# A change to a kernel

A Trainium2 kernel in raw Bass. Each change is traced through the code before it is run; then its result is given, and at the end why.

## The reference

~~~python
import numpy as np
import jax
import jax.numpy as jnp
def _softmax(x, axis=-1):
    return jax.nn.softmax(x, axis=axis)
def _gelu(x):
    return jax.nn.gelu(x, approximate=True)
def _silu(x):
    return jax.nn.silu(x)
def _sigmoid(x):
    return jax.nn.sigmoid(x)
def _layernorm(x, axis=-1, eps=1e-05):
    m = jnp.mean(x, axis=axis, keepdims=True)
    v = jnp.var(x, axis=axis, keepdims=True)
    return (x - m) / jnp.sqrt(v + eps)
def _scatter_add(tgt, idx, src, axis=0):
    return tgt.at[idx].add(src)
def _segment_sum(src, seg, n):
    return jax.ops.segment_sum(src, seg, n)
kernel_name = 'mk_rec_standalone_d1_rec_r8_47feda'
def setup_inputs(seed: int=0):
    np.random.seed(seed)
    _w = jnp.asarray
    def _rec_inputs():
        import jax
        import jax.numpy as jnp
        _rk = jax.random.key(seed)
        r_x = jax.random.bernoulli(jax.random.fold_in(_rk, 1), 0.0003262, (512, 12288)).astype(jnp.float32)
        return r_x
    r_x = _rec_inputs()
    def _L0_rec_setup():
        import jax, jax.numpy as jnp
        import numpy as np
        B = 256
        IN_DIM = 12288
        H1 = 256
        H2 = 32
        key = jax.random.key(seed)
        ks = jax.random.split(key, 7)
        x = (jax.random.uniform(ks[0], (B, IN_DIM), dtype=jnp.float32) < 32.0 / IN_DIM).astype(jnp.float32)
        s1 = 1.0 / np.sqrt(IN_DIM)
        s2 = 1.0 / np.sqrt(H1)
        s3 = 1.0 / np.sqrt(H2)
        return {'x': x, 'W1': jax.random.normal(ks[1], (H1, IN_DIM), dtype=jnp.float32) * s1, 'b1': jax.random.normal(ks[2], (H1,), dtype=jnp.float32) * s1, 'W2': jax.random.normal(ks[3], (H2, H1), dtype=jnp.float32) * s2, 'b2': jax.random.normal(ks[4], (H2,), dtype=jnp.float32) * s2, 'Wout': jax.random.normal(ks[5], (1, H2), dtype=jnp.float32) * s3, 'bout': jax.random.normal(ks[6], (1,), dtype=jnp.float32) * s3}
    _L0_rec_all = _L0_rec_setup()
    _L0_rec_in = {k: v for k, v in _L0_rec_all.items() if k in ('W1', 'b1', 'W2', 'b2', 'Wout', 'bout')}
    del _L0_rec_all
    return {'r_x': r_x, 'L0_rec_W1': _L0_rec_in['W1'], 'L0_rec_b1': _L0_rec_in['b1'], 'L0_rec_W2': _L0_rec_in['W2'], 'L0_rec_b2': _L0_rec_in['b2'], 'L0_rec_Wout': _L0_rec_in['Wout'], 'L0_rec_bout': _L0_rec_in['bout']}
def reference(r_x, L0_rec_W1, L0_rec_b1, L0_rec_W2, L0_rec_b2, L0_rec_Wout, L0_rec_bout):
    import jax
    import jax.numpy as jnp
    def _L0_rec_ref(x, W1, b1, W2, b2, Wout, bout):
        import jax, jax.numpy as jnp
        import numpy as np
        B = 256
        IN_DIM = 12288
        H1 = 256
        H2 = 32
        h1 = jax.nn.relu(jnp.dot(x, W1.T) + b1)
        h2 = jax.nn.relu(jnp.dot(h1, W2.T) + b2)
        out = jnp.dot(h2, Wout.T) + bout
        return out
    y = _L0_rec_ref(r_x, L0_rec_W1, L0_rec_b1, L0_rec_W2, L0_rec_b2, L0_rec_Wout, L0_rec_bout)
    return y
_drawn_inputs = setup_inputs
def setup_inputs(seed=0):
    import zlib
    import numpy as np
    out = dict(_drawn_inputs(seed))
    spreads = {}
    factors = {'L0_rec_b1': 4.287}
    for name, (base, spread) in spreads.items():
        noise = np.random.default_rng([zlib.crc32(name.encode()), seed]).standard_normal(out[name].shape)
        drawn = base * np.exp(spread * noise) if base else spread * noise
        out[name] = jnp.asarray(drawn.astype(out[name].dtype))
    for name, factor in factors.items():
        out[name] = (out[name] * factor).astype(out[name].dtype)
    return out
~~~

## The kernel

This version passes the check below.

~~~python
from contextlib import ExitStack
import concourse.bass as bass
from concourse import mybir
P = 128
NB = 512
T = 4
RING = 4
F32 = mybir.dt.float32
F32R = mybir.dt.float32r
BF16 = mybir.dt.bfloat16
U16 = mybir.dt.uint16
I32 = mybir.dt.int32
ACT = mybir.ActivationFunctionType
ALU = mybir.AluOpType
AX_X = mybir.AxisListType.X
def bass_three_layer_mlp(nc: bass.Bass, x, w1, b1, w2, b2, wout, bout, out):
    chunks = x.shape[0]
    h1_halves = w1.shape[2] // T // P
    h2_dim = w2.shape[2]
    H1 = h1_halves * P
    rounds = chunks // RING
    n_small = 5
    with ExitStack() as ctx:
        def sb(name, shape, dt=F32):
            return ctx.enter_context(nc.sbuf_tensor(name, shape, dt))
        def psum(name, shape):
            return ctx.enter_context(nc.psum_tensor(name, shape, F32))
        def sem(name):
            return ctx.enter_context(nc.semaphore(name))
        x_raw = sb("x_raw", [P, RING, T * NB])
        w_raw = sb("w_raw", [P, RING, T * H1])
        x_r = sb("x_r", [P, RING, T * NB], F32R)
        w_hi = sb("w_hi", [P, RING, T * H1], F32R)
        w_lo = sb("w_lo", [P, RING, T * H1], F32R)
        low_copy = sb("low_copy", [P, RING, T * NB], BF16)
        low_sums = sb("low_sums", [P, chunks])
        low_sum = sb("low_sum", [P, 1])
        ones = sb("ones", [P, 1])
        inexact = sb("inexact", [1, 1])
        zeros = sb("zeros", [P, NB], BF16)
        b1_sb = sb("b1_sb", [P, h1_halves])
        w2_sb = sb("w2_sb", [P, h1_halves, h2_dim])
        b2_sb = sb("b2_sb", [h2_dim, 1])
        wout_sb = sb("wout_sb", [h2_dim, 1])
        bout_sb = sb("bout_sb", [1, 1])
        h1 = sb("h1", [P, h1_halves, NB])
        h2 = sb("h2", [h2_dim, NB])
        y = sb("y", [1, NB])
        h1_ps = psum("h1_ps", [P, h1_halves, NB])
        h2_ps = psum("h2_ps", [h2_dim, NB])
        y_ps = psum("y_ps", [1, NB])
        inexact_ps = psum("inexact_ps", [1, 1])
        x_landed = [sem(f"x_landed{s}") for s in range(RING)]
        w_landed = [sem(f"w_landed{s}") for s in range(RING)]
        small_landed = sem("small_landed")
        zeros_set = sem("zeros_set")
        ones_set = sem("ones_set")
        x_rounded = sem("x_rounded")
        x_checked = sem("x_checked")
        w_hi_ready = sem("w_hi_ready")
        w_lo_ready = sem("w_lo_ready")
        slots_free = sem("slots_free")
        half_summed = [sem("half_summed0"), slots_free]
        h1_ready = [sem(f"h1_ready{m}") for m in range(h1_halves)]
        h2_summed = sem("h2_summed")
        h2_ready = sem("h2_ready")
        y_summed = sem("y_summed")
        y_ready = sem("y_ready")
        low_summed = sem("low_summed")
        inexact_summed = sem("inexact_summed")
        inexact_ready = sem("inexact_ready")
        out_stored = sem("out_stored")
        gx_landed = [sem(f"gx_landed{s}") for s in range(RING)]
        gw_landed = [sem(f"gw_landed{s}") for s in range(RING)]
        g_used = sem("g_used")
        block = ctx.enter_context(nc.Block())
        def inexact_flag(eng):
            eng.wait_ge(inexact_ready, 1)
            return eng.value_load(inexact[0:1, 0:1].bitcast(I32))
        @block.sync
        def _(sp):
            def load(c, s, x_sems, w_sems):
                sp.dma_start(w_raw[:, s, :], w1[c]).then_inc(w_sems[s], 16)
                sp.dma_start(x_raw[:, s, :], x[c]).then_inc(x_sems[s], 16)
            def store_y(n):
                sp.wait_ge(y_ready, n)
                sp.dma_start(out, y[:]).then_inc(out_stored, 16)
                sp.wait_ge(out_stored, 16 * n)
            for s in range(RING):
                load(s, s, x_landed, w_landed)
            for dst, src in ((b1_sb, b1), (w2_sb, w2), (b2_sb, b2), (wout_sb, wout), (bout_sb, bout)):
                sp.dma_start(dst[:], src).then_inc(small_landed, 16)
            with sp.Fori(0, rounds - 1) as r:
                for s in range(RING):
                    done = r * RING + (s + 1)
                    sp.wait_ge(w_lo_ready, done)
                    sp.wait_ge(x_rounded, done)
                    sp.wait_ge(x_checked, done)
                    load(r * RING + (s + RING), s, x_landed, w_landed)
            store_y(1)
            with sp.If(inexact_flag(sp) != 0):
                for s in range(RING):
                    load(s, s, gx_landed, gw_landed)
                with sp.Fori(0, rounds - 1) as r:
                    for s in range(RING):
                        sp.wait_ge(g_used, r * RING + (s + 1))
                        load(r * RING + (s + RING), s, gx_landed, gw_landed)
                store_y(2)
        @block.tensor
        def _(pe):
            def open_sums():
                for m in range(h1_halves):
                    last = nc.tensor.matmul(h1_ps[:, m, :], zeros[:, 0:P], zeros[:], start=True, stop=False,
                                            skip_group_check=True)
                return last
            def later_layers(n):
                for m in range(h1_halves):
                    pe.wait_ge(h1_ready[m], n)
                    last = nc.tensor.matmul(h2_ps[:], w2_sb[:, m, :], h1[:, m, :],
                                            start=(m == 0), stop=(m == h1_halves - 1))
                last.then_inc(h2_summed, 1)
                pe.wait_ge(h2_ready, n)
                nc.tensor.matmul(y_ps[:], wout_sb[:], h2[:], start=True, stop=True).then_inc(y_summed, 1)
            pe.wait_ge(zeros_set, 1)
            open_sums().then_inc(slots_free, RING)
            with pe.Fori(0, rounds) as r:
                for s in range(RING):
                    c = r * RING + (s + 1)
                    pe.wait_ge(w_lo_ready, c)
                    pe.wait_ge(x_rounded, c)
                    for m in range(h1_halves):
                        for t in range(T):
                            for w in (w_hi, w_lo):
                                last = nc.tensor.matmul(
                                    h1_ps[:, m, :], w[:, s, t * H1 + m * P:t * H1 + (m + 1) * P],
                                    x_r[:, s, t * NB:(t + 1) * NB], start=False, stop=False,
                                    skip_group_check=True)
                        last.then_inc(half_summed[m], 1)
            pe.wait_ge(small_landed, 16 * n_small)
            later_layers(1)
            pe.wait_ge(low_summed, 1)
            pe.wait_ge(ones_set, 1)
            nc.tensor.matmul(inexact_ps[:], low_sum[:], ones[:], start=True, stop=True).then_inc(inexact_summed, 1)
            with pe.If(inexact_flag(pe) != 0):
                open_sums()
                with pe.Fori(0, rounds) as r:
                    for s in range(RING):
                        pe.wait_ge(gw_landed[s], (r + 1) * 16)
                        pe.wait_ge(gx_landed[s], (r + 1) * 16)
                        for m in range(h1_halves):
                            for t in range(T):
                                last = nc.tensor.matmul(
                                    h1_ps[:, m, :], w_raw[:, s, t * H1 + m * P:t * H1 + (m + 1) * P],
                                    x_raw[:, s, t * NB:(t + 1) * NB], start=False, stop=False,
                                    skip_group_check=True)
                            last.then_inc(half_summed[m] if m < h1_halves - 1 else g_used, 1)
                later_layers(2)
        @block.vector
        def _(dve):
            nc.vector.memset(zeros[:], 0.0).then_inc(zeros_set, 1)
            nc.vector.memset(ones[:], 1.0).then_inc(ones_set, 1)
            with dve.Fori(0, rounds) as r:
                for s in range(RING):
                    c = r * RING + (s + 1)
                    dve.wait_ge(x_landed[s], (r + 1) * 16)
                    dve.wait_ge(slots_free, c)
                    nc.vector.tensor_copy(x_r[:, s, :], x_raw[:, s, :]).then_inc(x_rounded, 1)
                    dve.wait_ge(w_hi_ready, c)
                    nc.vector.tensor_tensor(w_lo[:, s, :], w_raw[:, s, :], w_hi[:, s, :].bitcast(F32),
                                            ALU.subtract).then_inc(w_lo_ready, 1)
            dve.wait_ge(x_checked, chunks)
            nc.vector.tensor_reduce(low_sum[:], low_sums[:], AX_X, ALU.add).then_inc(low_summed, 1)
            dve.wait_ge(inexact_summed, 1)
            nc.vector.tensor_copy(inexact[:], inexact_ps[:]).then_inc(inexact_ready, 1)
        @block.scalar
        def _(act):
            def biases_and_relus(n, halves_done):
                for m in range(h1_halves):
                    act.wait_ge(*halves_done[m])
                    nc.scalar.activation(h1[:, m, :], h1_ps[:, m, :], ACT.Relu,
                                         bias=b1_sb[:, m:m + 1]).then_inc(h1_ready[m], 1)
                act.wait_ge(h2_summed, n)
                nc.scalar.activation(h2[:], h2_ps[:], ACT.Relu, bias=b2_sb[:]).then_inc(h2_ready, 1)
                act.wait_ge(y_summed, n)
                if n > 1:
                    act.wait_ge(out_stored, 16 * (n - 1))
                nc.scalar.activation(y[:], y_ps[:], ACT.Identity, bias=bout_sb[:]).then_inc(y_ready, 1)
            act.wait_ge(small_landed, 16 * n_small)
            with act.Fori(0, rounds) as r:
                for s in range(RING):
                    c = r * RING + (s + 1)
                    act.wait_ge(w_landed[s], (r + 1) * 16)
                    act.wait_ge(slots_free, c)
                    nc.scalar.activation(w_hi[:, s, :], w_raw[:, s, :], ACT.Copy).then_inc(w_hi_ready, 1)
                    act.wait_ge(x_landed[s], (r + 1) * 16)
                    low = x_raw[:, s, :].bitcast(U16).rearrange("p (n h) -> p n h", h=2)[:, :, 0]
                    nc.scalar.activation(low_copy[:, s, :], low, ACT.Copy,
                                         accum_out=low_sums[:, bass.ds(r * RING + s, 1)]).then_inc(x_checked, 1)
            biases_and_relus(1, [(half_summed[0], chunks), (half_summed[1], RING + chunks)])
            with act.If(inexact_flag(act) != 0):
                biases_and_relus(2, [(half_summed[0], 2 * chunks), (g_used, chunks)])
def kernel(r_x, L0_rec_W1, L0_rec_b1, L0_rec_W2, L0_rec_b2, L0_rec_Wout, L0_rec_bout):
    import numpy as np
    import concourse.bacc as bacc
    from concourse.bass_utils import run_bass_kernel_spmd as run
    def chunked(a):
        rows, K = a.shape
        return np.ascontiguousarray(a.reshape(rows, K // (P * T), P, T).transpose(1, 2, 3, 0)).reshape(
            K // (P * T), P, T * rows)
    def halves(a):
        rows, H1 = a.shape
        return np.ascontiguousarray(a.reshape(rows, H1 // P, P).transpose(2, 1, 0))
    r_x, W1, b1, W2, b2, Wout, bout = (
        np.asarray(a) for a in (r_x, L0_rec_W1, L0_rec_b1, L0_rec_W2, L0_rec_b2, L0_rec_Wout, L0_rec_bout))
    arrays = {
        "x": chunked(r_x),
        "w1": chunked(W1),
        "b1": np.ascontiguousarray(b1.reshape(-1, P).T),
        "w2": halves(W2),
        "b2": b2.reshape(-1, 1),
        "wout": np.ascontiguousarray(Wout.T),
        "bout": bout.reshape(1, 1),
    }
    nc = bacc.Bacc("TRN2", target_bir_lowering=False, num_devices=1)
    args = [nc.dram_tensor(n, a.shape, mybir.dt.from_np(a.dtype), kind="ExternalInput").ap() for n, a in arrays.items()]
    out = nc.dram_tensor("out", (1, r_x.shape[0]), F32, kind="ExternalOutput").ap()
    bass_three_layer_mlp(nc, *args, out)
    r = run(nc, [arrays], core_ids=[0])
    return r.results[0]["out"].reshape(-1, 1)
~~~

## The check

Each version is built for the chip and then run in the instruction-level simulator with its race detector on. The run must end, and the outputs must be finite and agree with the reference within bounds. A version can fail by a data race, a semaphore race, a deadlock, NaN or inf, wrong values, a read of memory that it has not written, or a refusal by the build. The simulator fills memory that was never written with NaN and refuses most reads of bytes that still belong to an earlier tile.

## Change 1, to the kernel above

~~~diff
--- before.py
+++ after.py
@@ -5,6 +5,7 @@
 NB = 512
 T = 4
 RING = 4
+ENDS = [2, 1, 1]
 F32 = mybir.dt.float32
 F32R = mybir.dt.float32r
 BF16 = mybir.dt.bfloat16
@@ -15,11 +16,33 @@
 AX_X = mybir.AxisListType.X
 def bass_three_layer_mlp(nc: bass.Bass, x, w1, b1, w2, b2, wout, bout, out):
     chunks = x.shape[0]
-    h1_halves = w1.shape[2] // T // P
-    h2_dim = w2.shape[2]
-    H1 = h1_halves * P
+    halves = w1.shape[2] // T // P
+    H1 = halves * P
+    H2 = w2.shape[2]
+    HE = H2 + 1
+    blocks = NB // P
+    LEFT = NB // 2
     rounds = chunks // RING
+    tiles = chunks * T
     n_small = 5
+    checks = chunks + 2 * (len(ENDS) - 1)
+    FIRST, LAST = (0, 0), (rounds - 1, RING - 1)
+    FIRST_ROUND = [(0, s) for s in range(RING)]
+    def is_chunk(r, s, *places):
+        return isinstance(r, int) and (r, s) in places
+    def x_parts(r, s):
+        sizes = ENDS[::-1] if is_chunk(r, s, FIRST) else ENDS if is_chunk(r, s, LAST) else [T]
+        return [(sum(sizes[:i]), n) for i, n in enumerate(sizes)]
+    def tiles_before(r, s):
+        return r * (RING * T) + s * T
+    def over_chunks(eng, step):
+        for s in range(RING):
+            step(0, s)
+        with eng.Fori(1, rounds - 1) as r:
+            for s in range(RING):
+                step(r, s)
+        for s in range(RING):
+            step(rounds - 1, s)
     with ExitStack() as ctx:
         def sb(name, shape, dt=F32):
             return ctx.enter_context(nc.sbuf_tensor(name, shape, dt))
@@ -33,172 +56,224 @@
         w_hi = sb("w_hi", [P, RING, T * H1], F32R)
         w_lo = sb("w_lo", [P, RING, T * H1], F32R)
         low_copy = sb("low_copy", [P, RING, T * NB], BF16)
-        low_sums = sb("low_sums", [P, chunks])
+        low_sums = sb("low_sums", [P, checks])
         low_sum = sb("low_sum", [P, 1])
-        ones = sb("ones", [P, 1])
         inexact = sb("inexact", [1, 1])
         zeros = sb("zeros", [P, NB], BF16)
-        b1_sb = sb("b1_sb", [P, h1_halves])
-        w2_sb = sb("w2_sb", [P, h1_halves, h2_dim])
-        b2_sb = sb("b2_sb", [h2_dim, 1])
-        wout_sb = sb("wout_sb", [h2_dim, 1])
-        bout_sb = sb("bout_sb", [1, 1])
-        h1 = sb("h1", [P, h1_halves, NB])
-        h2 = sb("h2", [h2_dim, NB])
-        y = sb("y", [1, NB])
-        h1_ps = psum("h1_ps", [P, h1_halves, NB])
-        h2_ps = psum("h2_ps", [h2_dim, NB])
-        y_ps = psum("y_ps", [1, NB])
+        ones = sb("ones", [P, P])
+        table_warm = sb("table_warm", [P, 1])
+        b1_sb = sb("b1_sb", [P, halves])
+        w2_sb = sb("w2_sb", [P, halves, HE])
+        b2_sb = sb("b2_sb", [1, blocks, HE])
+        wout_sb = sb("wout_sb", [P, blocks, HE])
+        h1 = sb("h1", [P, halves, NB])
+        products = sb("products", [P, blocks, HE])
+        y = sb("y", [P, blocks])
+        h1_ps = psum("h1_ps", [P, halves, NB])
+        h2_ps = psum("h2_ps", [P, blocks, HE])
         inexact_ps = psum("inexact_ps", [1, 1])
         x_landed = [sem(f"x_landed{s}") for s in range(RING)]
         w_landed = [sem(f"w_landed{s}") for s in range(RING)]
+        first_part_landed = [sem(f"first_part_landed{i}") for i in range(len(ENDS) - 1)]
+        last_part_landed = [sem(f"last_part_landed{i}") for i in range(len(ENDS) - 1)]
         small_landed = sem("small_landed")
         zeros_set = sem("zeros_set")
         ones_set = sem("ones_set")
+        frames_set = sem("frames_set")
         x_rounded = sem("x_rounded")
-        x_checked = sem("x_checked")
         w_hi_ready = sem("w_hi_ready")
         w_lo_ready = sem("w_lo_ready")
-        slots_free = sem("slots_free")
-        half_summed = [sem("half_summed0"), slots_free]
-        h1_ready = [sem(f"h1_ready{m}") for m in range(h1_halves)]
+        x_checked = sem("x_checked")
+        tiles_summed = [sem(f"tiles_summed{m}") for m in range(halves)]
+        h1_left_ready = sem("h1_left_ready")
+        h1_right_ready = sem("h1_right_ready")
         h2_summed = sem("h2_summed")
-        h2_ready = sem("h2_ready")
-        y_summed = sem("y_summed")
+        products_ready = sem("products_ready")
         y_ready = sem("y_ready")
+        out_stored = sem("out_stored")
         low_summed = sem("low_summed")
         inexact_summed = sem("inexact_summed")
         inexact_ready = sem("inexact_ready")
-        out_stored = sem("out_stored")
+        wout_spread = sem("wout_spread")
         gx_landed = [sem(f"gx_landed{s}") for s in range(RING)]
         gw_landed = [sem(f"gw_landed{s}") for s in range(RING)]
-        g_used = sem("g_used")
+        g_tiles_summed = [sem(f"g_tiles_summed{m}") for m in range(halves)]
         block = ctx.enter_context(nc.Block())
+        def x_part_landed(r, s, i):
+            if i == len(x_parts(r, s)) - 1:
+                return x_landed[s], (r + 1) * 16
+            return (first_part_landed if is_chunk(r, s, FIRST) else last_part_landed)[i], 16
         def inexact_flag(eng):
             eng.wait_ge(inexact_ready, 1)
             return eng.value_load(inexact[0:1, 0:1].bitcast(I32))
+        def half(tensor, s, t, m):
+            return tensor[:, s, t * H1 + m * P:t * H1 + (m + 1) * P]
         @block.sync
         def _(sp):
-            def load(c, s, x_sems, w_sems):
-                sp.dma_start(w_raw[:, s, :], w1[c]).then_inc(w_sems[s], 16)
-                sp.dma_start(x_raw[:, s, :], x[c]).then_inc(x_sems[s], 16)
+            def load(r, s):
+                if not is_chunk(r, s, *FIRST_ROUND):
+                    sp.wait_ge(w_lo_ready, tiles_before(r - 1, s + 1))
+                    sp.wait_ge(x_rounded, tiles_before(r - 1, s + 1))
+                    sp.wait_ge(x_checked, tiles_before(r - 1, s + 1))
+                c = r * RING + s
+                sp.dma_start(w_raw[:, s, :], w1[c]).then_inc(w_landed[s], 16)
+                for i, (t, n) in enumerate(x_parts(r, s)):
+                    cols = slice(t * NB, (t + n) * NB)
+                    sp.dma_start(x_raw[:, s, cols], x[c][:, cols]).then_inc(x_part_landed(r, s, i)[0], 16)
+                if is_chunk(r, s, (0, RING - 1)):
+                    load_small()
+            def load_small():
+                sp.wait_ge(frames_set, 3)
+                sp.dma_start(b1_sb[:], b1).then_inc(small_landed, 16)
+                sp.dma_start(w2_sb[:, :, 0:H2], w2).then_inc(small_landed, 16)
+                sp.dma_start(b2_sb[:, :, 0:H2], b2.unsqueeze(1).broadcast_to([1, blocks, H2])).then_inc(small_landed, 16)
+                sp.dma_start(wout_sb[:, 0, 0:H2], wout.broadcast_to([P, H2])).then_inc(small_landed, 16)
+                sp.dma_start(wout_sb[:, 0, H2:HE], bout.broadcast_to([P, 1])).then_inc(small_landed, 16)
             def store_y(n):
                 sp.wait_ge(y_ready, n)
                 sp.dma_start(out, y[:]).then_inc(out_stored, 16)
                 sp.wait_ge(out_stored, 16 * n)
-            for s in range(RING):
-                load(s, s, x_landed, w_landed)
-            for dst, src in ((b1_sb, b1), (w2_sb, w2), (b2_sb, b2), (wout_sb, wout), (bout_sb, bout)):
-                sp.dma_start(dst[:], src).then_inc(small_landed, 16)
-            with sp.Fori(0, rounds - 1) as r:
-                for s in range(RING):
-                    done = r * RING + (s + 1)
-                    sp.wait_ge(w_lo_ready, done)
-                    sp.wait_ge(x_rounded, done)
-                    sp.wait_ge(x_checked, done)
-                    load(r * RING + (s + RING), s, x_landed, w_landed)
+            over_chunks(sp, load)
             store_y(1)
             with sp.If(inexact_flag(sp) != 0):
                 for s in range(RING):
-                    load(s, s, gx_landed, gw_landed)
-                with sp.Fori(0, rounds - 1) as r:
+                    sp.dma_start(w_raw[:, s, :], w1[s]).then_inc(gw_landed[s], 16)
+                    sp.dma_start(x_raw[:, s, :], x[s]).then_inc(gx_landed[s], 16)
+                with sp.Fori(1, rounds) as r:
                     for s in range(RING):
-                        sp.wait_ge(g_used, r * RING + (s + 1))
-                        load(r * RING + (s + RING), s, gx_landed, gw_landed)
+                        sp.wait_ge(g_tiles_summed[halves - 1], tiles_before(r - 1, s + 1))
+                        sp.dma_start(w_raw[:, s, :], w1[r * RING + s]).then_inc(gw_landed[s], 16)
+                        sp.dma_start(x_raw[:, s, :], x[r * RING + s]).then_inc(gx_landed[s], 16)
                 store_y(2)
         @block.tensor
         def _(pe):
             def open_sums():
-                for m in range(h1_halves):
-                    last = nc.tensor.matmul(h1_ps[:, m, :], zeros[:, 0:P], zeros[:], start=True, stop=False,
-                                            skip_group_check=True)
-                return last
-            def later_layers(n):
-                for m in range(h1_halves):
-                    pe.wait_ge(h1_ready[m], n)
-                    last = nc.tensor.matmul(h2_ps[:], w2_sb[:, m, :], h1[:, m, :],
-                                            start=(m == 0), stop=(m == h1_halves - 1))
+                for m in range(halves):
+                    nc.tensor.matmul(h1_ps[:, m, :], zeros[:, 0:P], zeros[:], start=True, stop=False,
+                                     skip_group_check=True)
+            def multiply(r, s):
+                before = tiles_before(r, s)
+                for t0, n in x_parts(r, s):
+                    if t0 == 0:
+                        pe.wait_ge(w_lo_ready, before + T)
+                    pe.wait_ge(x_rounded, before + (t0 + n))
+                    for m in range(halves):
+                        for t in range(t0, t0 + n):
+                            for w in (w_lo, w_hi):
+                                last = nc.tensor.matmul(h1_ps[:, m, :], half(w, s, t, m),
+                                                        x_r[:, s, t * NB:(t + 1) * NB], start=False, stop=False,
+                                                        skip_group_check=True)
+                        last.then_inc(tiles_summed[m], n)
+            def second_layer(n):
+                nc.tensor.matmul(h2_ps[:], ones[0:1, :], b2_sb[:], start=True, stop=False, skip_group_check=True)
+                for m in range(halves):
+                    for j in range(blocks):
+                        if j == 0:
+                            pe.wait_ge(h1_left_ready, halves * (n - 1) + m + 1)
+                        if j == LEFT // P:
+                            pe.wait_ge(h1_right_ready, halves * (n - 1) + m + 1)
+                        last = nc.tensor.matmul(h2_ps[:, j, :], h1[:, m, j * P:(j + 1) * P], w2_sb[:, m, :],
+                                                start=False, stop=(m == halves - 1), skip_group_check=True)
                 last.then_inc(h2_summed, 1)
-                pe.wait_ge(h2_ready, n)
-                nc.tensor.matmul(y_ps[:], wout_sb[:], h2[:], start=True, stop=True).then_inc(y_summed, 1)
             pe.wait_ge(zeros_set, 1)
-            open_sums().then_inc(slots_free, RING)
-            with pe.Fori(0, rounds) as r:
-                for s in range(RING):
-                    c = r * RING + (s + 1)
-                    pe.wait_ge(w_lo_ready, c)
-                    pe.wait_ge(x_rounded, c)
-                    for m in range(h1_halves):
-                        for t in range(T):
-                            for w in (w_hi, w_lo):
-                                last = nc.tensor.matmul(
-                                    h1_ps[:, m, :], w[:, s, t * H1 + m * P:t * H1 + (m + 1) * P],
-                                    x_r[:, s, t * NB:(t + 1) * NB], start=False, stop=False,
-                                    skip_group_check=True)
-                        last.then_inc(half_summed[m], 1)
+            open_sums()
+            over_chunks(pe, multiply)
             pe.wait_ge(small_landed, 16 * n_small)
-            later_layers(1)
+            pe.wait_ge(ones_set, 1)
+            second_layer(1)
             pe.wait_ge(low_summed, 1)
-            pe.wait_ge(ones_set, 1)
-            nc.tensor.matmul(inexact_ps[:], low_sum[:], ones[:], start=True, stop=True).then_inc(inexact_summed, 1)
+            nc.tensor.matmul(inexact_ps[:], low_sum[:], ones[:, 0:1], start=True, stop=True).then_inc(inexact_summed, 1)
             with pe.If(inexact_flag(pe) != 0):
                 open_sums()
                 with pe.Fori(0, rounds) as r:
                     for s in range(RING):
                         pe.wait_ge(gw_landed[s], (r + 1) * 16)
                         pe.wait_ge(gx_landed[s], (r + 1) * 16)
-                        for m in range(h1_halves):
+                        for m in range(halves):
                             for t in range(T):
-                                last = nc.tensor.matmul(
-                                    h1_ps[:, m, :], w_raw[:, s, t * H1 + m * P:t * H1 + (m + 1) * P],
-                                    x_raw[:, s, t * NB:(t + 1) * NB], start=False, stop=False,
-                                    skip_group_check=True)
-                            last.then_inc(half_summed[m] if m < h1_halves - 1 else g_used, 1)
-                later_layers(2)
+                                last = nc.tensor.matmul(h1_ps[:, m, :], half(w_raw, s, t, m),
+                                                        x_raw[:, s, t * NB:(t + 1) * NB], start=False, stop=False,
+                                                        skip_group_check=True)
+                            last.then_inc(g_tiles_summed[m], T)
+                pe.wait_ge(products_ready, 1)
+                second_layer(2)
         @block.vector
         def _(dve):
             nc.vector.memset(zeros[:], 0.0).then_inc(zeros_set, 1)
             nc.vector.memset(ones[:], 1.0).then_inc(ones_set, 1)
-            with dve.Fori(0, rounds) as r:
-                for s in range(RING):
-                    c = r * RING + (s + 1)
-                    dve.wait_ge(x_landed[s], (r + 1) * 16)
-                    dve.wait_ge(slots_free, c)
-                    nc.vector.tensor_copy(x_r[:, s, :], x_raw[:, s, :]).then_inc(x_rounded, 1)
-                    dve.wait_ge(w_hi_ready, c)
-                    nc.vector.tensor_tensor(w_lo[:, s, :], w_raw[:, s, :], w_hi[:, s, :].bitcast(F32),
-                                            ALU.subtract).then_inc(w_lo_ready, 1)
-            dve.wait_ge(x_checked, chunks)
+            nc.vector.memset(w2_sb[:], 0.0).then_inc(frames_set, 1)
+            nc.vector.memset(b2_sb[:], 1.0).then_inc(frames_set, 1)
+            nc.vector.memset(wout_sb[:], 0.0).then_inc(frames_set, 1)
+            def round_x_and_split_w(r, s):
+                before = tiles_before(r, s)
+                if not is_chunk(r, s, *FIRST_ROUND):
+                    dve.wait_ge(tiles_summed[halves - 1], tiles_before(r - 1, s + 1))
+                if is_chunk(r, s, FIRST, LAST):
+                    split_w(before, s)
+                for i, (t, n) in enumerate(x_parts(r, s)):
+                    dve.wait_ge(*x_part_landed(r, s, i))
+                    cols = slice(t * NB, (t + n) * NB)
+                    nc.vector.tensor_copy(x_r[:, s, cols], x_raw[:, s, cols]).then_inc(x_rounded, n)
+                if not is_chunk(r, s, FIRST, LAST):
+                    split_w(before, s)
+            def split_w(before, s):
+                dve.wait_ge(w_hi_ready, before + T)
+                nc.vector.tensor_tensor(w_lo[:, s, :], w_raw[:, s, :], w_hi[:, s, :].bitcast(F32),
+                                        ALU.subtract).then_inc(w_lo_ready, T)
+            def right_half_and_last_layer(n, summed):
+                for m in range(halves):
+                    dve.wait_ge(summed[m], tiles)
+                    nc.vector.tensor_scalar(h1[:, m, LEFT:NB], h1_ps[:, m, LEFT:NB], b1_sb[:, m:m + 1], 0.0,
+                                            ALU.add, ALU.max).then_inc(h1_right_ready, 1)
+                dve.wait_ge(h2_summed, n)
+                nc.vector.scalar_tensor_tensor(products[:], h2_ps[:], 0.0, wout_sb[:], ALU.max,
+                                               ALU.mult).then_inc(products_ready, 1)
+                dve.wait_ge(products_ready, n)
+                if n > 1:
+                    dve.wait_ge(out_stored, 16 * (n - 1))
+                nc.vector.tensor_reduce(y[:], products[:], AX_X, ALU.add).then_inc(y_ready, 1)
+            def spread_wout():
+                for j in range(1, blocks):
+                    last = nc.vector.tensor_copy(wout_sb[:, j, :], wout_sb[:, 0, :])
+                last.then_inc(wout_spread, 1)
+            over_chunks(dve, round_x_and_split_w)
+            dve.wait_ge(small_landed, 16 * n_small)
+            spread_wout()
+            dve.wait_ge(wout_spread, 1)
+            right_half_and_last_layer(1, tiles_summed)
+            dve.wait_ge(x_checked, tiles)
             nc.vector.tensor_reduce(low_sum[:], low_sums[:], AX_X, ALU.add).then_inc(low_summed, 1)
             dve.wait_ge(inexact_summed, 1)
             nc.vector.tensor_copy(inexact[:], inexact_ps[:]).then_inc(inexact_ready, 1)
+            with dve.If(inexact_flag(dve) != 0):
+                right_half_and_last_layer(2, g_tiles_summed)
         @block.scalar
         def _(act):
-            def biases_and_relus(n, halves_done):
-                for m in range(h1_halves):
-                    act.wait_ge(*halves_done[m])
-                    nc.scalar.activation(h1[:, m, :], h1_ps[:, m, :], ACT.Relu,
-                                         bias=b1_sb[:, m:m + 1]).then_inc(h1_ready[m], 1)
-                act.wait_ge(h2_summed, n)
-                nc.scalar.activation(h2[:], h2_ps[:], ACT.Relu, bias=b2_sb[:]).then_inc(h2_ready, 1)
-                act.wait_ge(y_summed, n)
-                if n > 1:
-                    act.wait_ge(out_stored, 16 * (n - 1))
-                nc.scalar.activation(y[:], y_ps[:], ACT.Identity, bias=bout_sb[:]).then_inc(y_ready, 1)
+            act.wait_ge(zeros_set, 1)
+            nc.scalar.activation(table_warm[:], zeros[:, 0:1], ACT.Relu)
+            def top_of_w_and_check_x(r, s):
+                before = tiles_before(r, s)
+                if not is_chunk(r, s, *FIRST_ROUND):
+                    act.wait_ge(tiles_summed[halves - 1], tiles_before(r - 1, s + 1))
+                act.wait_ge(w_landed[s], (r + 1) * 16)
+                nc.scalar.activation(w_hi[:, s, :], w_raw[:, s, :], ACT.Copy).then_inc(w_hi_ready, T)
+                low = x_raw[:, s, :].bitcast(U16).rearrange("p (n h) -> p n h", h=2)[:, :, 0]
+                for i, (t, n) in enumerate(x_parts(r, s)):
+                    act.wait_ge(*x_part_landed(r, s, i))
+                    cols = slice(t * NB, (t + n) * NB)
+                    at = i if is_chunk(r, s, FIRST) else r * RING + (s + len(ENDS) - 1 + i)
+                    nc.scalar.activation(low_copy[:, s, cols], low[:, cols], ACT.Copy,
+                                         accum_out=low_sums[:, bass.ds(at, 1)]).then_inc(x_checked, n)
+            def left_half(summed):
+                for m in range(halves):
+                    act.wait_ge(summed[m], tiles)
+                    nc.scalar.activation(h1[:, m, 0:LEFT], h1_ps[:, m, 0:LEFT], ACT.Relu,
+                                         bias=b1_sb[:, m:m + 1]).then_inc(h1_left_ready, 1)
+            over_chunks(act, top_of_w_and_check_x)
             act.wait_ge(small_landed, 16 * n_small)
-            with act.Fori(0, rounds) as r:
-                for s in range(RING):
-                    c = r * RING + (s + 1)
-                    act.wait_ge(w_landed[s], (r + 1) * 16)
-                    act.wait_ge(slots_free, c)
-                    nc.scalar.activation(w_hi[:, s, :], w_raw[:, s, :], ACT.Copy).then_inc(w_hi_ready, 1)
-                    act.wait_ge(x_landed[s], (r + 1) * 16)
-                    low = x_raw[:, s, :].bitcast(U16).rearrange("p (n h) -> p n h", h=2)[:, :, 0]
-                    nc.scalar.activation(low_copy[:, s, :], low, ACT.Copy,
-                                         accum_out=low_sums[:, bass.ds(r * RING + s, 1)]).then_inc(x_checked, 1)
-            biases_and_relus(1, [(half_summed[0], chunks), (half_summed[1], RING + chunks)])
+            left_half(tiles_summed)
             with act.If(inexact_flag(act) != 0):
-                biases_and_relus(2, [(half_summed[0], 2 * chunks), (g_used, chunks)])
+                left_half(g_tiles_summed)
 def kernel(r_x, L0_rec_W1, L0_rec_b1, L0_rec_W2, L0_rec_b2, L0_rec_Wout, L0_rec_bout):
     import numpy as np
     import concourse.bacc as bacc
@@ -217,13 +292,13 @@
         "w1": chunked(W1),
         "b1": np.ascontiguousarray(b1.reshape(-1, P).T),
         "w2": halves(W2),
-        "b2": b2.reshape(-1, 1),
-        "wout": np.ascontiguousarray(Wout.T),
+        "b2": b2.reshape(1, -1),
+        "wout": Wout,
         "bout": bout.reshape(1, 1),
     }
     nc = bacc.Bacc("TRN2", target_bir_lowering=False, num_devices=1)
     args = [nc.dram_tensor(n, a.shape, mybir.dt.from_np(a.dtype), kind="ExternalInput").ap() for n, a in arrays.items()]
-    out = nc.dram_tensor("out", (1, r_x.shape[0]), F32, kind="ExternalOutput").ap()
+    out = nc.dram_tensor("out", (P, r_x.shape[0] // P), F32, kind="ExternalOutput").ap()
     bass_three_layer_mlp(nc, *args, out)
     r = run(nc, [arrays], core_ids=[0])
-    return r.results[0]["out"].reshape(-1, 1)
+    return np.ascontiguousarray(r.results[0]["out"].T).reshape(-1, 1)
~~~

### Trace

1. Hunks in order.
- Constants: `ENDS = [2, 1, 1]`; `halves`, `HE = H2 + 1`, `blocks`, `LEFT`, `tiles`, `checks`; helpers `x_parts`, `tiles_before`, `over_chunks`.
- SBUF: `low_sums` widens, `ones` becomes [128,128], `table_warm` and `products` are new, `w2_sb`, `b2_sb`, `wout_sb` and `y` are reshaped, `h2` goes.
- PSUM: `h2_ps` becomes [128,4,33], `y_ps` goes.
- Semaphores: part semaphores, `frames_set`, `tiles_summed`, left/right ready, `products_ready`, `wout_spread`, `g_tiles_summed`; `slots_free` goes.
- SP: `load` split by parts, broadcast small loads.
- PE: `multiply` counts in tiles; `second_layer` uses `h1` as stationary operand.
- DVE: frame memsets, rounding, right half of layer one, last layer.
- ACT: table warm, top split, check of x, left half.
- Host: `b2`, `wout` and `out` shapes, transpose at return.

2. Numbers. K = 12288 and P*T = 512 give 24 chunks, 6 rounds and 96 tiles. `H1` = 256, `halves` = 2, `H2` = 32, `HE` = 33, `blocks` = 4, `LEFT` = 256. `over_chunks` runs round 0 as int, rounds 1 to 4 in `Fori`, round 5 as int. The large tensors still total 131072 bytes per partition.

3. Do the parts cover x? Chunk (0,0) gives (0,1), (1,1), (2,2). Chunk (5,3) gives (0,2), (2,1), (3,1). All others give (0,4). The last part increments `x_landed[s]`, earlier ones use their own semaphore at 16. For (5,3) the final wait is `x_landed[3]` >= 96, and six loads ended there. No two DMAs in flight share a counted semaphore except `small_landed`, which is awaited only at its full 80.

4. Is each ring slot protected? SP for (1,0) waits for 4 on `w_lo_ready`, `x_rounded` and `x_checked`. DVE reached `w_lo_ready` only after `w_hi_ready`, so ACT's read of `w_raw` is finished too. A middle trip, r = 3, s = 2: the bound is 2*16 + 3*4 = 44, which is chunk 10, the slot's previous holder. For (5,3) the bound is 80, chunk 19. The removed `slots_free` wait is replaced by `tiles_summed[halves - 1]` with the same bound, before both DVE and ACT overwrite `x_r`, `w_lo` and `w_hi`. Matmuls complete in program order per the Trainium skill's TensorE page, so half 1's count covers half 0's reads.

5. Can the new waits form a cycle? For (0,0), ACT writes `w_hi` before it checks x, DVE splits w, then rounds part by part; PE waits for `w_lo_ready` 4 and `x_rounded` 1, 2, 4. For (5,3), ACT needs 80 tiles summed, PE gets there from earlier chunks, and DVE then needs `w_hi_ready` 96. SP pauses at `frames_set` >= 3 after chunk 3's loads, but DVE issues those memsets first and needs nothing for them. The chain always moves forward.

6. `low_sums`: (0,0) writes columns 0, 1, 2; (0,1) writes 3; (5,3) writes 25, 26, 27. `checks` is 24 + 4 = 28, so every column read by the reduce is written. `x_checked` ends at 96, matching `dve.wait_ge(x_checked, tiles)`.

7. Small tensors. Memsets of `w2_sb`, `b2_sb` and `wout_sb` are counted in `frames_set` before the DMAs over them. `w2_sb[:, :, 32]` stays 0, `b2_sb[:, :, 32]` stays 1, `wout_sb[:, 0, 32]` becomes bout. Column 32 of `h2_ps` is therefore 1 and contributes bout once. `spread_wout` fills blocks 1 to 3 after `small_landed`; DVE waits for `wout_spread` before the read. VectorE is a strict FIFO, so the third copy's increment follows the others.

8. Second layer. `ones[0:1, :]` by `b2_sb` writes all [128,4,33] with `start=True` in 528 bytes of one bank. It sets the bits over all 132 columns, and each later matmul accumulates. Stationary `h1[:, m, j*128:...]` by moving [128,33] fits `h2_ps[:, j, :]`. Blocks 0 and 1 wait for the left count m+1, blocks 2 and 3 for the right. `scalar_tensor_tensor` has a single PSUM tensor input, `h2_ps`, which the engine allows. `products_ready` is awaited before the reduce reads `products`.

9. Could `inexact_ps` share a bank with the now smaller `h2_ps`? The allocator's placement is not printed. The matmul into `inexact_ps` waits for `low_summed`, which DVE issues after its read of `h2_ps`, so a shared bank is ordered in that stretch as well. The repeated pass waits for `products_ready` and the flag.

10. Output: y[p, j] is batch j*128 + p; `out` is (128, 4); `.T` reshaped gives j*128 + p. The order is right. In the repeated pass `out_stored` 16 guards `y`.

11. The layer-one evacuation is now divided between two engines. ACT does `act.wait_ge(summed[m], tiles)` and then reads `h1_ps[:, m, 0:LEFT]`. DVE does `dve.wait_ge(summed[m], tiles)` and then reads `h1_ps[:, m, LEFT:NB]`. `h1_ps` is [128, 2, 512] fp32, so each m is exactly 2048 bytes, one bank. Both reads cover all four quadrants.

12. Does anything order these two? Both wait on the same PE count, 96 for m = 0. `h1_left_ready` is awaited only by PE, and so is `h1_right_ready`. ACT finishes its x checks and waits for `small_landed`; DVE waits for `small_landed` and runs three short copies. With both idle by the last matmuls, both start on bank 0 as `tiles_summed[0]` reaches 96, and may meet again on bank 1. In the former kernel only ACT read `h1_ps`.

13. Do disjoint columns excuse it? The Trainium skill's PSUM page says that ScalarE and VectorE on one bank and quadrant at once raise a collision, read against read and disjoint columns included, and that the readers mostly get wrong data. As a byte-level race there is no conflict, since both only read. The finding rests on the bank rule: an unordered bank conflict.

14. Remaining: while bank 0 is read, PE writes bank 1, a separate bank. `table_warm` reads `zeros` after `zeros_set`. The writes of `h1` are disjoint by column. Nothing else is open.

15. Weighing. Indices, counts, slot reuse and arithmetic close. The one fault is the concurrent ACT and DVE read of each `h1_ps` bank, with no semaphore between them. Whether the detector treats two reads of one bank as a conflict cannot be seen from the code, and if it does not, the version should pass. The forecast is a PSUM bank conflict at the left/right split, held with moderate confidence.

Verdict before the run: it fails with a data race (chance of passing: 46 in 100).

### Result

The version failed with a data race.

~~~text
PsumBankConflict: PSUM bank conflict (core 0): Activation READ(h1_ps) and the earlier DVE READ(h1_ps) both use PSUM bank 0, partitions 0-31, and nothing orders them: the earlier instruction is DVE instruction #61 and engine Activation is only synchronized with DVE instructions through #57.
Prior Instruction I-702 : DVE TensorScalarPtr wait:S[tiles_summed0]>=96 out=[dt.float32@h1_set+256:[[1024, 128], [1, 256]]] in=[dt.float32@h1_ps_set+256:[[1024, 128], [1, 256]], dt.float32@b1_sb_set:[[2, 128], [1, 1]], 0] op0=AluOpType.add reverse0=False op1=AluOpType.max reverse1=False apply_transpose=False is_tensor_scalar_addr=False is_scalar_tensor_tensor=False is_tensor_tensor_scan=False negate_second_output=False  update:S[h1_right_ready]++1
Current Instruction I-847 : ACT Activation wait:S[tiles_summed0]>=96 out=[dt.float32@h1_set:[[1024, 128], [1, 256]]] in=[dt.float32@h1_ps_set:[[1024, 128], [1, 256]], dt.float32@b1_sb_set:[[2, 128], [1, 1]], 1, 0] func=ActivationFunctionType.Relu  update:S[h1_left_ready]++1
~~~

## Trying a fix

Steps 11 to 13 found this fault. The Activation READ is I-847, the DVE READ is I-702, also called #61, on bank 0; Activation knows DVE only through #57. Bank 1 has the same gap. DVE must wait for `h1_left_ready` per bank, in both passes.

~~~diff
--- before.py
+++ after.py
@@ -224,4 +224,5 @@
                 for m in range(halves):
                     dve.wait_ge(summed[m], tiles)
+                    dve.wait_ge(h1_left_ready, halves * (n - 1) + m + 1)
                     nc.vector.tensor_scalar(h1[:, m, LEFT:NB], h1_ps[:, m, LEFT:NB], b1_sb[:, m:m + 1], 0.0,
                                             ALU.add, ALU.max).then_inc(h1_right_ready, 1)
~~~

DVE now reads each bank only after ACT's read of it has completed, at counts 1 and 2, then 3 and 4 in the repeated pass. ACT's left half waits for nothing that DVE issues later, so no cycle forms, and ACT alone increments `h1_left_ready`, in order. The left/right split stays. The residual risk is a fault in the second or last layer, which the stopped run may not have reached. Chance of passing: 88 in 100.

The patched version passed the check.

The run confirms that the extra wait on `h1_left_ready` orders the two reads of each `h1_ps` bank in the first pass; it was made in the simulator, not on a chip. The patch cures the fault. It gives up ACT and DVE reading one bank together; ACT may still read m = 1 while DVE reads m = 0. The inputs are zeros and ones, so the flag is 0 and the repeated pass's counts 3 and 4 were not run.

## Why change 1 failed

The deciding rule is on the Trainium skill's PSUM page: it goes by bank and quadrant, not by bytes, and it holds for reads against reads. Before the change ACT alone read `h1_ps`, so no two engines read one of its banks.

A chip would be harmed whenever the reads overlap: the page reports status 1004 and mostly wrong data for colliding readers. That overlap is likely here, not run.

The trace in hindsight. Steps 11 to 13 decided it, and they hold: one 2048-byte bank per m, and one count of 96 that releases both readers. The result settles step 15's doubt: the detector does count two reads of one bank. The message names bank 0 only; the same pair of waits stands before the reads of m = 1, which no run showed failing. Step 9 left the placement of `inexact_ps` open because the allocator is not printed, and closed it by ordering instead. The trace named no second fault, and the patched version passed with the one wait added.

To carry over. When work on a PSUM tensor is split between ScalarE and VectorE, check that the split falls between banks (or quadrants), or that a semaphore orders the two engines on each bank; a column split inside one bank, released by one shared semaphore, leaves the two engines unordered, and they collide wherever they overlap in a quadrant, even if both sides only read.
